# A change to a kernel

A Trainium2 kernel in raw Bass. Each change is traced through the code before it is run; then its result is given, and at the end why.

## The inputs

From the reference program:

~~~python
kernel_name = 'mk_gnn_resnorm_d1_gnn_r8_cb563f'
_drawn_inputs = setup_inputs
def setup_inputs(seed: int=0):
    np.random.seed(seed)
    _w = jnp.asarray
    def _rec_inputs():
        import jax
        import jax.numpy as jnp
        _gk = jax.random.key(seed)
        x = -0.0008691 + 1 * jax.random.normal(jax.random.fold_in(_gk, 1), (12500, 128), jnp.float32)
        _s = jax.random.randint(jax.random.fold_in(_gk, 2), (100000,), 0, 12500, jnp.int32)
        _d = jax.random.randint(jax.random.fold_in(_gk, 3), (100000,), 0, 12500, jnp.int32)
        _loop = jnp.arange(12500, dtype=jnp.int32)
        src = jnp.concatenate([_s, _d, _loop])
        dst = jnp.concatenate([_d, _s, _loop])
        _o = jnp.argsort(dst, stable=True)
        src = src[_o]
        dst = dst[_o]
        return (x, src, dst)
    x, src, dst = _rec_inputs()
    def _L0_gnn_setup():
        import jax, jax.numpy as jnp
        import numpy as np
        N_NODES = 1250
        N_EDGES = 80000
        D_IN = 128
        D_OUT = 128
        key = jax.random.key(seed)
        ks = jax.random.split(key, 8)
        x = jax.random.normal(ks[0], (N_NODES, D_IN), dtype=jnp.float32)
        edge_index = jax.random.randint(ks[1], (2, N_EDGES), 0, N_NODES, dtype=jnp.int64)
        batch = jnp.zeros((N_NODES,), dtype=jnp.int64)
        s_in = 1.0 / np.sqrt(D_IN)
        s_out = 1.0 / np.sqrt(D_OUT)
        W_lin = jax.random.uniform(ks[2], (D_OUT, D_IN), jnp.float32, -s_in, s_in)
        b_lin = jax.random.uniform(ks[3], (D_OUT,), jnp.float32, -s_in, s_in)
        W_gate = jax.random.uniform(ks[4], (1, D_IN), jnp.float32, -s_in, s_in)
        b_gate = jax.random.uniform(ks[5], (1,), jnp.float32, -s_in, s_in)
        W_out = jax.random.uniform(ks[6], (D_OUT, D_OUT), jnp.float32, -s_out, s_out)
        b_out = jax.random.uniform(ks[7], (D_OUT,), jnp.float32, -s_out, s_out)
        return {'x': x, 'edge_index': edge_index, 'batch': batch, 'W_lin': W_lin, 'b_lin': b_lin, 'W_gate': W_gate, 'b_gate': b_gate, 'W_out': W_out, 'b_out': b_out}
    _L0_gnn_all = _L0_gnn_setup()
    _L0_gnn_in = {k: v for k, v in _L0_gnn_all.items() if k in ('W_lin', 'b_lin', 'W_gate', 'b_gate', 'W_out', 'b_out')}
    del _L0_gnn_all
    return {'x': x, 'src': src, 'dst': dst, 'L0_gnn_W_lin': _L0_gnn_in['W_lin'], 'L0_gnn_b_lin': _L0_gnn_in['b_lin'], 'L0_gnn_W_gate': _L0_gnn_in['W_gate'], 'L0_gnn_b_gate': _L0_gnn_in['b_gate'], 'L0_gnn_W_out': _L0_gnn_in['W_out'], 'L0_gnn_b_out': _L0_gnn_in['b_out']}
def setup_inputs(seed=0):
    import zlib
    import numpy as np
    out = dict(_drawn_inputs(seed))
    spreads = {}
    factors = {}
    for name, (base, spread) in spreads.items():
        noise = np.random.default_rng([zlib.crc32(name.encode()), seed]).standard_normal(out[name].shape)
        drawn = base * np.exp(spread * noise) if base else spread * noise
        out[name] = jnp.asarray(drawn.astype(out[name].dtype))
    for name, factor in factors.items():
        out[name] = (out[name] * factor).astype(out[name].dtype)
    return out
~~~

## The kernel

This version passes the check below. Parts that the changes do not touch are left out, as marked.

~~~python
import numpy as np
import concourse.bass as bass
from concourse import mybir
from contextlib import ExitStack
F32 = mybir.dt.float32
BF16 = mybir.dt.bfloat16
I32 = mybir.dt.int32
ALU = mybir.AluOpType
ACT = mybir.ActivationFunctionType
AX = mybir.AxisListType
ENGINE = mybir.EngineType
P = 128
NODES, FEAT, EDGES = 12500, 128, 212500
BLOCKS = -(-NODES // P)
LAST_ROWS = NODES - (BLOCKS - 1) * P
DST_BITS, PLACE_BITS = 14, 8
BLOCK_SHIFT = DST_BITS + PLACE_BITS
KEY_BASE = 0x40000000
PAD_PLACE = 255
DST_MASK, PLACE_MASK = (1 << DST_BITS) - 1, (1 << PLACE_BITS) - 1
LAST_KEY = KEY_BASE | (BLOCKS - 1) << BLOCK_SHIFT | PAD_PLACE << DST_BITS
LOG_COLS, LOG_ROWS = 8, 7
BIG = 7
LOG_BIG = LOG_COLS + LOG_ROWS
LOG_KEYS = LOG_BIG + 3
BCOLS = 1 << LOG_COLS
COLS = BIG * BCOLS
KEYS = P * COLS
HALF = COLS // 2
BANK = 512
PARTS = [(0, 4), (4, 7)]
LAG = 2
MAIN_COLS = 1656
REST_ROWS, REST_COLS = 14, 38
PAD_AT = MAIN_COLS + REST_COLS
TAIL_ROWS = 16
LO, HI, HCOLS = 16, 7, 4
EDGE_COLS = 1696
HGROUPS = EDGE_COLS // HCOLS
T = 40
CHUNKS = 44
TILES = (EDGES + BLOCKS * (P - 1)) // P
BATCH = 4
NB = T // BATCH
EARLY = 4 * BATCH
WIDTH = FEAT + 1
ROW = FEAT + 2
NODE_ROWS, NODE_COLS = 125, 100
GATE_COLS = 10
NEG = -1.0e30
GB = 7
GROUPS = BLOCKS // GB
def check_shapes():
    assert P * MAIN_COLS + REST_ROWS * REST_COLS == EDGES and NODE_ROWS * NODE_COLS == NODES
    assert EARLY % BATCH == 0 and CHUNKS % 4 == 0 and (CHUNKS - 1) * T + EARLY < TILES <= CHUNKS * T and (CHUNKS + 1) * T * P < KEYS + TAIL_ROWS * P
    assert PAD_AT + BLOCKS <= COLS and PAD_AT <= EDGE_COLS <= COLS and PARTS[1][0] * BCOLS <= MAIN_COLS and HALF >= GB * FEAT and GB == 7
    assert LO * HI >= BLOCKS and BLOCKS % GB == 0 and GROUPS % 2 == 0
def as_float(bits):
    return float(np.array([bits], np.uint32).view(np.float32)[0])
def graph_attention(nc, x, src, dst, w_lin, b_lin, w_gate, b_gate, w_out, b_out, out):
    check_shapes()
    with ExitStack() as ctx:
        def sb(name, shape, dt=F32):
            return ctx.enter_context(nc.sbuf_tensor(name, shape, dt))
        def sem(name):
            return ctx.enter_context(nc.semaphore(name))
        table = nc.dram_tensor("node_table", (NODES, ROW), F32).ap()
        skeys = nc.dram_tensor("sorted_keys", (1 + KEYS + TAIL_ROWS * P,), I32).ap()
        rows_a, rows_b = sb("rows_a", [P, COLS]), sb("rows_b", [P, COLS])
        turn_a, turn_b = sb("turn_a", [P, COLS]), sb("turn_b", [P, COLS])
        src_i, dst_i = turn_a.ap().bitcast(I32), turn_b.ap().bitcast(I32)
        part_i = rows_b.ap().bitcast(I32)
        lohi_b = turn_b.ap().bitcast(BF16)
        nodes_sb = sb("nodes_sb", [P, 13000])
        node_rows = nodes_sb[0:NODE_ROWS, 0:NODE_COLS * ROW].rearrange("p (n f) -> p n f", f=ROW)
        sums = nodes_sb[:, 0:BLOCKS * WIDTH]
        arena = sb("arena", [P, 23 * EDGE_COLS // 2 + EDGE_COLS])
        onehot = arena[:, 0:23 * EDGE_COLS // 2].bitcast(BF16).rearrange("p (g c k) -> p g c k", c=LO + HI, k=HCOLS)
        part2_i = arena[:, 23 * EDGE_COLS // 2:23 * EDGE_COLS // 2 + EDGE_COLS].bitcast(I32)
        gathered_rows = [arena[:, k * T * ROW:(k + 1) * T * ROW].rearrange("p (t f) -> p t f", f=ROW) for k in range(2)]
        gate_prod = sb("gate_prod", [P, GATE_COLS, FEAT])
        gate_junk = sb("gate_junk", [P, FEAT])
        gate_sum = sb("gate_sum", [P, NODE_COLS])
        wg = sb("wg", [P, FEAT])
        bg = sb("bg", [P, 1])
        iota_i, iota_row = sb("iota_i", [P, P], I32), sb("iota_row", [P, P])
        part_idx_i, part_idx = sb("part_idx_i", [P, 1], I32), sb("part_idx", [P, 1])
        ident = sb("ident", [P, P])
# ... lines 89 to 131 left out
        def again(buf, k, width):
            return buf[:, k * HALF:k * HALF + GB * width].rearrange("p (c f) -> p c f", f=width)
        x_grp, y_grp, pooled = ([again(buf, k, FEAT) for k in range(2)] for buf in (rows_a, rows_b, turn_a))
        resid = [again(turn_b, k, FEAT) for k in range(2)]
        pooled_t = [arena[:, k * HALF:k * HALF + GB * P].rearrange("p (c f) -> p c f", f=P) for k in range(2)]
        free_at = 2 * T * ROW
        inv_den = arena[:, free_at:free_at + BLOCKS]
        ratio = arena[:, free_at + BLOCKS:free_at + 2 * BLOCKS]
        share = arena[:, free_at + 2 * BLOCKS:free_at + 8 * BLOCKS].rearrange("p (b k) -> p b k", k=6)
# ... lines 141 to 150 left out
        bank = [ctx.enter_context(nc.psum_tensor(f"bank{k}", [P, 512], F32)) for k in range(8)]
        hist_ps = bank[7][0:LO * HCOLS, 0:HI * HCOLS].rearrange("p (h k) -> p h k", k=HCOLS)
        count_ps = bank[6][:, 0:HI * LO]
        gate_rows = bank[4][0:T, 0:P]
        tile_block_ps, tile_pen_ps, tile_max_ps = bank[6][0:1, 256:256 + T], bank[6][0:1, 384:384 + T], bank[5][0:1, 128:128 + T]
        carry_ps = bank[5][0:T, 192:193]
        prep_ps = bank[6][:, 0:2 * T].rearrange("p (a t) -> p a t", a=2)
        expo_ps = bank[7][:, 0:2 * T].rearrange("p (a t) -> p a t", a=2)
        def tile_ps(slot):
            return bank[slot // 2][:, (slot % 2) * 256:(slot % 2) * 256 + WIDTH]
        src_loaded, dst_loaded, x_loaded, weights_loaded = sem("src_loaded"), sem("dst_loaded"), sem("x_loaded"), sem("weights_loaded")
        iotas_ready, consts_ready = sem("iotas_ready"), sem("consts_ready")
        prod_ready, prod_used, gates_ready, ones_ready = sem("prod_ready"), sem("prod_used"), sem("gates_ready"), sem("ones_ready")
        table_stored, keys_stored, zero_ready = sem("table_stored"), sem("keys_stored"), sem("zero_ready")
        onehots_ready, hist_ready, spread_ready, counts_ready = sem("onehots_ready"), sem("hist_ready"), sem("spread_ready"), sem("counts_ready")
        wo_turned, wo_copied, wc_ready, wc_copied = sem("wo_turned"), sem("wo_copied"), sem("wc_ready"), sem("wc_copied")
        bias_iota_ready, bias_split, bias_spread, bias_copied = sem("bias_iota_ready"), sem("bias_split"), sem("bias_spread"), sem("bias_copied")
# ... lines 168 to 173 left out
        rows_gathered = [sem(f"rows_gathered{k}") for k in range(2)]
        gather_buf_free, late_gathered = sem("gather_buf_free"), sem("late_gathered")
        gates_turned, run_max_done, tile_max_turned, carry_done, carry_turned = (
            sem("gates_turned"), sem("run_max_done"), sem("tile_max_turned"), sem("carry_done"), sem("carry_turned"))
# ... lines 178 to 195 left out
        def cols_of(g):
            return slice(PARTS[g][0] * BCOLS, PARTS[g][1] * BCOLS)
        def banks_of(k, back, g):
            lo, hi = PARTS[g][0] * BCOLS, PARTS[g][1] * BCOLS
            for n in range(2):
                at = lo + n * BANK
                yield bank[4 * back + 2 * g + n], at, min(BANK, hi - at), 4 * (k - LOG_COLS - 1) + 2 * back + n + 1
        def loop(engine, start, end):
            return nc.Fori(start, end, engines=[engine], hint_back_edge=True)
        block = ctx.enter_context(nc.Block())
        def group_of(a, g, parts):
            if parts == "whole":
                return a[bass.ds(g * GB * P, GB * P), :].rearrange("(c p) f -> p c f", p=P)
            if parts == "full":
                return a[g * GB * P:g * GB * P + (GB - 1) * P, :].rearrange("(c p) f -> p c f", p=P)
            return a[NODES - LAST_ROWS:NODES, :]
        @block.sync
        def _(sp):
            main, rest = slice(0, P * MAIN_COLS), slice(P * MAIN_COLS, EDGES)
            sp.dma_start(src_i[:, 0:MAIN_COLS], src[main].rearrange("(p n) -> p n", n=MAIN_COLS)).then_inc(src_loaded, 16)
            sp.wait_ge(blank_ready, 1)
            sp.dma_start(src_i[0:REST_ROWS, MAIN_COLS:PAD_AT], src[rest].rearrange("(p n) -> p n", n=REST_COLS)).then_inc(src_loaded, 16)
            sp.dma_start(dst_i[:, 0:MAIN_COLS], dst[main].rearrange("(p n) -> p n", n=MAIN_COLS)).then_inc(dst_loaded, 16)
            sp.dma_start(dst_i[0:REST_ROWS, MAIN_COLS:PAD_AT], dst[rest].rearrange("(p n) -> p n", n=REST_COLS)).then_inc(dst_loaded, 16)
            sp.dma_start(node_rows[:, :, 0:FEAT], x.rearrange("(p n) f -> p n f", n=NODE_COLS)).then_inc(x_loaded, 16)
            sp.wait_ge(gates_ready, 1)
            sp.wait_ge(ones_ready, 1)
            sp.dma_start(table.rearrange("(p n) f -> p n f", n=NODE_COLS), node_rows).then_inc(table_stored, 16)
            sp.wait_ge(zero_ready, 1)
            sp.dma_start(skeys[0:1].rearrange("(a n) -> a n", a=1), zero_key[:, :]).then_inc(keys_stored, 16)
            sp.dma_start(skeys[1 + KEYS:].rearrange("(p n) -> p n", n=P), iota_i[0:TAIL_ROWS, :]).then_inc(keys_stored, 16)
            def store_keys(g):
                sp.wait_ge(steps_done[g], all_steps)
                lo, hi = PARTS[g]
                sp.dma_start(skeys[1 + lo * P * BCOLS:1 + hi * P * BCOLS].rearrange("(b p c) -> p b c", p=P, c=BCOLS),
                             rows_a.ap().bitcast(I32)[:, cols_of(g)].rearrange("p (b c) -> p b c", c=BCOLS)).then_inc(part_stored[g], 16)
            def load_chunk(i, par):
                for shift in range(3):
                    sp.dma_start(k3[par][:, shift, :],
                                 skeys[bass.ds(i * (T * P) + shift, T * P)].rearrange("(t n) -> t n", n=P)).then_inc(k3_loaded[par], 16)
            store_keys(0)
            sp.wait_ge(keys_stored, 32)
            sp.wait_ge(part_stored[0], 16)
            load_chunk(0, 0)
# ... lines 240 to 247 left out
            load_chunk(CHUNKS - 1, 1)
            def load_x(g, par, last=False):
                if last:
                    sp.dma_start(x_grp[par][:, 0:GB - 1, :], group_of(x, g, "full")).then_inc(x_in[par], 16)
                    sp.dma_start(x_grp[par][0:LAST_ROWS, GB - 1, :], group_of(x, g, "rest")).then_inc(x_in[par], 16)
                else:
                    sp.dma_start(x_grp[par][:, :, :], group_of(x, g, "whole")).then_inc(x_in[par], 16)
            def store(g, par, last=False):
                sp.wait_ge(out_ready, g + 1)
                if last:
                    sp.dma_start(group_of(out, g, "full"), y_grp[par][:, 0:GB - 1, :]).then_inc(stored[par], 16)
                    sp.dma_start(group_of(out, g, "rest"), y_grp[par][0:LAST_ROWS, GB - 1, :]).then_inc(stored[par], 16)
                else:
                    sp.dma_start(group_of(out, g, "whole"), y_grp[par][:, :, :]).then_inc(stored[par], 16)
            def step(g, par, last=False):
                sp.wait_ge(y_used, g + 3)
                load_x(g + 2, par, last)
                store(g, par)
# ... lines 266 to 273 left out
            store(GROUPS - 1, 1, last=True)
            sp.wait_ge(stored[0], 16 * (GROUPS // 2))
            sp.wait_ge(stored[1], 16 * (GROUPS // 2 + 1))
            sp.wait_ge(table_stored, 16)
        @block.gpsimd
        def _(pool):
            pool.iota(iota_i[:, :], [[1, P]], base=0, channel_multiplier=0)
            pool.iota(part_idx_i[:, :], [[1, 1]], base=0, channel_multiplier=1)
            pool.iota(padkey_i[:, :], [[1, BLOCKS]], base=0, channel_multiplier=0)
            pool.iota(diag_i[:, :, :], [[-1, HCOLS], [-HCOLS, LO]], base=0, channel_multiplier=1)
            pool.drain().then_inc(iotas_ready, 1)
            pool.wait_ge(x_loaded, 16)
            pool.wait_ge(weights_loaded, 16 * 6)
            pool.memset(node_rows[:, :, FEAT:FEAT + 1], 1.0).then_inc(ones_ready, 1)
            for c in range(NODE_COLS // GATE_COLS):
                if c > 0:
                    pool.wait_ge(prod_used, c)
                pool.tensor_tensor(gate_prod[0:NODE_ROWS], node_rows[:, c * GATE_COLS:(c + 1) * GATE_COLS, 0:FEAT],
                                   wg[0:NODE_ROWS].unsqueeze(1).to_broadcast([NODE_ROWS, GATE_COLS, FEAT]),
                                   ALU.mult).then_inc(prod_ready, 1)
            pool.wait_ge(table_stored, 16)
            pool.memset(sums, 0.0).then_inc(sums_blank, 1)
            pool.wait_ge(hist_ready, 1)
            pool.iota(bias_at_i[:, :, :, :], [[-6, GB], [-1, 3], [1, 6 * GB]], base=0, channel_multiplier=-3)
            pool.drain().then_inc(bias_iota_ready, 1)
            def gather(par, tiles, gathered):
                for t in tiles:
                    pool.indirect_dma_start(out=gathered_rows[par][:, t, :], out_offset=None, in_=table[:, :],
                                            in_offset=bass.IndirectOffsetOnAxis(ap=gather_at[par][:, t:t + 1], axis=0)
                                            ).then_inc(gathered, 16)
            def gather_chunks(j, last=False):
                for c in range(4):
                    par = c % 2
                    pool.wait_ge(prep_copied, 4 * j + (c + 1))
                    pool.wait_ge(gather_buf_free, 4 * j + (c + 1))
                    pool.nop(nofuse=True)
                    early = EARLY if last and c == 3 else T
                    gather(par, range(early), rows_gathered[par])
                    gather(par, range(early, TILES - (CHUNKS - 1) * T if last and c == 3 else T), late_gathered)
            with loop(ENGINE.Pool, 0, CHUNKS // 4 - 1) as j:
                gather_chunks(j)
            gather_chunks(CHUNKS // 4 - 1, last=True)
            def pool_group(g, par):
                if not (isinstance(g, int) and g < 2):
                    pool.wait_ge(pooled_turned, g - 1)
                here = sums[:, bass.ds(g * GB * WIDTH, GB * WIDTH)].rearrange("p (c w) -> p c w", w=WIDTH)
                pool.tensor_tensor(pooled[par][:, :, :], here[:, :, 0:FEAT],
                                   inv_den[:, bass.ds(g * GB, GB)].unsqueeze(2).to_broadcast([P, GB, FEAT]),
                                   ALU.mult).then_inc(pooled_ready, 1)
            pool.wait_ge(dens_ready, 1)
            pool_group(0, 0)
            pool_group(1, 1)
            with loop(ENGINE.Pool, 1, GROUPS // 2) as j:
                pool_group(2 * j, 0)
                pool_group(2 * j + 1, 1)
        @block.scalar
        def _(act):
            act.dma_start(wg[:, :], w_gate.partition_broadcast(P)).then_inc(weights_loaded, 16)
            act.dma_start(bg[:, :], b_gate.rearrange("(a n) -> a n", a=1).partition_broadcast(P)).then_inc(weights_loaded, 16)
            act.dma_start(wl_sb[:, :], w_lin).then_inc(weights_loaded, 16)
            act.dma_start(wo_sb[:, :], w_out).then_inc(weights_loaded, 16)
            act.dma_start(bl_col[:, :], b_lin.rearrange("(n a) -> n a", a=1)).then_inc(weights_loaded, 16)
            act.dma_start(bias2[1:2, :], b_out.rearrange("(a n) -> a n", a=1)).then_inc(weights_loaded, 16)
            act.wait_ge(wo_turned, 1)
            act.activation(wo_t[:, :], bank[4][:, 0:P], ACT.Copy).then_inc(wo_copied, 1)
            act.wait_ge(wc_ready, 1)
            act.activation(wc_t[:, :], bank[5][:, 0:P], ACT.Copy)
            act.activation(bias2[0:1, :], bank[5][0:1, P:2 * P], ACT.Copy).then_inc(wc_copied, 1)
            act.wait_ge(weights_loaded, 16 * 6)
            for c in range(NODE_COLS // GATE_COLS):
                act.wait_ge(prod_ready, c + 1)
                for n in range(GATE_COLS):
                    at = c * GATE_COLS + n
                    last = act.activation(gate_junk[0:NODE_ROWS], gate_prod[0:NODE_ROWS, n, :], ACT.Copy,
                                          accum_out=gate_sum[0:NODE_ROWS, at:at + 1])
                    act.drain()
                act.drain().then_inc(prod_used, 1)
            act.activation(node_rows[:, :, FEAT + 1], gate_sum[0:NODE_ROWS, :], ACT.Identity,
                           bias=bg[0:NODE_ROWS, 0:1]).then_inc(gates_ready, 1)
            for k, back, g, _ in turning:
                into = rows_a if back else turn_a
                for ps, at, n, filled in banks_of(k, back, g):
                    act.wait_ge(turned[g], filled)
                    act.activation(into[:, at:at + n], ps[:, 0:n], ACT.Copy).then_inc(turn_copied[g], 1)
            def copy_prep(i, par):
                act.wait_ge(prep_turned, i + 1)
                act.activation(gather_at[par][:, :], prep_ps[:, 0, :], ACT.Copy)
                act.activation(place_t[par][:, :], prep_ps[:, 1, :], ACT.Copy)
                act.activation(offs[par][:, :], tile_block_ps, ACT.Copy)
                act.activation(tile_pen[par][:, :], tile_pen_ps, ACT.Copy)
                act.drain().then_inc(prep_copied, 1)
            def weigh(i, par, tiles=slice(0, T)):
                act.wait_ge(expo_turned, i + 1)
                act.activation(weights[par][:, :, tiles], expo_ps[:, :, tiles], ACT.Exp).then_inc(weights_ready, 1)
            copy_prep(0, 0)
            act.wait_ge(bias_spread, 1)
            for c, n in ((0, 4), (4, GB - 4)):
                last = act.activation(bias_of[:, c:c + n, :], bank[c // 4][0:6 * GB, 0:n * P].rearrange("p (c f) -> p c f", f=P), ACT.Copy)
            last.then_inc(bias_copied, 1)
            with loop(ENGINE.Activation, 0, CHUNKS // 2 - 1) as j:
                for par in range(2):
# ... lines 375 to 380 left out
            def copy_pooled(g, par):
                act.wait_ge(pooled_turned, g + 1)
                for c, n in ((0, 4), (4, GB - 4)):
                    act.activation(pooled_t[par][:, c:c + n, :], bank[2 * par + c // 4][:, 0:n * P].rearrange("p (c f) -> p c f", f=P), ACT.Copy)
                act.activation(share_t[par][:, :], bank[2 * par + 1][0:6 * GB, 3 * P:], ACT.Copy)
                act.drain().then_inc(pooled_copied, 1)
            def take_root(g, par):
                act.wait_ge(var_ready, g + 1)
                act.activation(std[par][:, :], mean_var[par][:, :, 1], ACT.Sqrt, bias=eps_col[:, 0:1]).then_inc(std_ready, 1)
# ... lines 390 to 402 left out
            def step(g, par, stores, more=True):
                take_root(g, par)
                if more:
                    copy_pooled(g + 2, par)
                normalise(g, par, stores)
# ... lines 408 to 415 left out
        def _(pe):
# ... lines 417 to 432 left out
            for k, back, g, steps in turning:
# ... lines 434 to 438 left out
                for ps, at, n, _ in banks_of(k, back, g):
                    for q in range(0, n, P):
                        last = pe.transpose(ps[:, q:q + P], from_[:, at + q:at + q + P], ident[:, :])
                    last.then_inc(turned[g], 1)
            pe.drain().then_inc(gather_buf_free, 2)
            def turn_prep(i):
                pe.wait_ge(prep_done, i + 1)
                if not (isinstance(i, int) and i == 0):
                    pe.wait_ge(prep_copied, i)
                pe.nop(nofuse=True)
                pe.transpose(prep_ps[:, 0, :], dst_f[:, :], ident[0:T, 0:T])
                pe.transpose(prep_ps[:, 1, :], place_f[:, :], ident[0:T, 0:T])
                pe.transpose(tile_block_ps, sums_at[:, :], ident[0:T, 0:T])
            def turn_pen(i, par):
                pe.transpose(tile_pen_ps, pen_tile[par][:, P - 1:P], ident[0:T, 0:T]).then_inc(prep_turned, 1)
            turn_prep(0)
            turn_pen(0, 0)
            pe.wait_ge(bias_split, 1)
            for c in range(GB):
                for k in range(3):
                    last = pe.matmul(bank[c // 4][0:6 * GB, (c % 4) * P:(c % 4 + 1) * P], lhsT=bias_at[:, c, k, :],
                                     rhs=bias_parts[:, k, :], start=k == 0, stop=k == 2)
            last.then_inc(bias_spread, 1)
            pe.wait_ge(bias_copied, 1)
            def turn_softmax(i, par, n=T):
                pe.nop(nofuse=True)
                pe.transpose(gate_rows[0:n], gathered_rows[par][:, 0:n, FEAT + 1], ident[:, :]).then_inc(gates_turned, 1)
                pe.wait_ge(run_max_done, i + 1)
                pe.nop(nofuse=True)
                pe.transpose(tile_max_ps[:, 0:n], run_max[0:n, P - 1:P], ident[0:n, 0:n]).then_inc(tile_max_turned, 1)
                pe.wait_ge(carry_done, i + 1)
                pe.nop(nofuse=True)
                pe.transpose(carry_ps[0:n], carry[0:1, 0:n], ident[0:1, 0:1]).then_inc(carry_turned, 1)
                pe.wait_ge(expo_done, i + 1)
                pe.nop(nofuse=True)
                pe.transpose(expo_ps[:, 0, 0:n], expo[0:n, 0, :], ident[0:n, 0:n])
                pe.transpose(expo_ps[:, 1, 0:n], expo[0:n, 1, :], ident[0:n, 0:n]).then_inc(expo_turned, 1)
            def sum_tiles(i, par, batches):
                for b in batches:
                    pe.wait_ge(spread_done, i * NB + (b + 1))
                    pe.wait_ge(sums_added, i * T + (b + 1) * BATCH)
                    for u in range(BATCH):
                        slot = (b % 2) * BATCH + u
                        last = pe.matmul(tile_ps(slot), lhsT=spread[:, slot, :],
                                         rhs=gathered_rows[par][:, b * BATCH + u, 0:WIDTH], start=True, stop=True)
                    last.then_inc(tiles_summed, 1)
            with loop(ENGINE.PE, 0, CHUNKS // 2 - 1) as j:
                for par in range(2):
                    i = 2 * j + par
                    turn_prep(i + 1)
                    turn_pen(i + 1, 1 - par)
                    pe.wait_ge(rows_gathered[par], 16 * T * j + 16 * T)
                    turn_softmax(i, par)
                    sum_tiles(i, par, range(NB))
                    pe.drain().then_inc(gather_buf_free, 1)
            turn_prep(CHUNKS - 1)
            turn_pen(CHUNKS - 1, 1)
            pe.wait_ge(rows_gathered[0], 16 * T * (CHUNKS // 2))
            turn_softmax(CHUNKS - 2, 0)
            sum_tiles(CHUNKS - 2, 0, range(NB))
            pe.wait_ge(rows_gathered[1], 16 * T * (CHUNKS // 2 - 1) + 16 * EARLY)
            turn_softmax(CHUNKS - 1, 1, EARLY)
            sum_tiles(CHUNKS - 1, 1, range(EARLY // BATCH))
            pe.wait_ge(late_gathered, 16 * (TILES - (CHUNKS - 1) * T - EARLY))
            turn_softmax(CHUNKS, 1)
            sum_tiles(CHUNKS - 1, 1, range(EARLY // BATCH, NB))
            def turn_pooled(g, par):
                pe.wait_ge(pooled_ready, g + 1)
                if g >= 2:
                    pe.wait_ge(pooled_copied, g - 1)
                for c in range(GB):
                    pe.transpose(bank[2 * par + c // 4][:, (c % 4) * P:(c % 4 + 1) * P], pooled[par][:, c, :], ident[:, :])
                if g == 0:
                    pe.wait_ge(share_ready, 1)
                pe.transpose(bank[2 * par + 1][0:6 * GB, 3 * P:], share[:, g * GB:(g + 1) * GB, :].rearrange("p c k -> p (c k)"),
                             ident[:, :]).then_inc(pooled_turned, 1)
            def project(g, par):
                pe.wait_ge(pooled_copied, g + 1)
                pe.wait_ge(y_used, g + 1)
                for c in range(GB):
                    to = bank[4 + 2 * par + c // 4][:, (c % 4) * P:(c % 4 + 1) * P]
                    pe.matmul(to, lhsT=pooled_t[par][:, c, :], rhs=wc_t[:, :], start=True, stop=False)
                    last = pe.matmul(to, lhsT=share_t[par][:, :], rhs=bias_of[:, c, :], start=False, stop=True)
                last.then_inc(y_ready, 1)
            turn_pooled(0, 0)
            turn_pooled(1, 1)
# ... lines 525 to 529 left out
        def _(dve):
            dve.memset(zero_key[:, :], 0).then_inc(zero_ready, 1)
            dve.memset(turn_a[:, MAIN_COLS:EDGE_COLS], as_float(0x7FFF0000))
            dve.memset(turn_b[:, MAIN_COLS:EDGE_COLS], 0.0)
# ... lines 534 to 579 left out
            def prepare(i, j_uses, par):
                dve.wait_ge(k3_loaded[par], j_uses * 48 + 48)
                own = k3[par][:, 1, :]
                dve.tensor_scalar(node_i[:, :, :], k3[par][:, :, :], DST_BITS, None, ALU.logical_shift_right)
                dve.tensor_scalar(dst_r[:, :], own, DST_MASK, None, ALU.bitwise_and)
                dve.tensor_scalar(place_r[:, :], own, DST_BITS, PLACE_MASK, ALU.logical_shift_right, ALU.bitwise_and)
                dve.tensor_scalar(prev_place_i[:, :], k3[par][:, 0, 0:1], DST_BITS, PLACE_MASK, ALU.logical_shift_right, ALU.bitwise_and)
                dve.tensor_scalar(block_i[:, :], k3[par][:, 1, 0:1], BLOCK_SHIFT, 127, ALU.logical_shift_right, ALU.bitwise_and)
                dve.drain().then_inc(k3_used, 1)
                if not (isinstance(i, int) and i == 0):
                    dve.wait_ge(prep_turned, i)
                dve.tensor_copy(node_f[:, :, :], node_i[:, :, :])
                dve.tensor_copy(dst_f[:, :], dst_r[:, :])
                dve.tensor_copy(place_f[:, :], place_r[:, :])
                dve.tensor_copy(prev_place[par][:, :], prev_place_i[:, :])
                dve.tensor_scalar(sums_at[:, :], block_i[:, :], float(WIDTH), None, ALU.mult)
                dve.drain()
                dve.tensor_scalar(pen_tile[par][:, :], node_f[:, 1, :], node_f[:, 0, 0:1], NEG, ALU.not_equal, ALU.mult)
                dve.tensor_tensor(differs[:, :, :], node_f[:, 1:2, :].to_broadcast([T, 2, P]), node_f[:, 0:3:2, :], ALU.not_equal)
                dve.drain()
                dve.tensor_scalar(pen[par][:, :, :], differs[:, :, :], NEG, None, ALU.mult)
                dve.tensor_scalar(goes_on[par][:, :], pen_tile[par][:, 0:1], 0.0, None, ALU.is_equal)
                dve.drain().then_inc(prep_done, 1)
            rows, turns = (rows_a, rows_b), (turn_a, turn_b)
            done = [0, 0]
            def after_last(g):
                if done[g]:
                    dve.wait_ge(steps_done[g], done[g])
            def step_ends(g, ins):
                ins.then_inc(steps_done[g], 1)
                done[g] += 1
            def exchange_mirrored(g, a, b, k):
                va, vb = (v[:, cols_of(g)].rearrange("p (a t j) -> p a t j", t=2, j=1 << (k - 1)) for v in (a, b))
                after_last(g)
                dve.tensor_tensor(vb[:, :, 0, :], va[:, :, 0, :], va[:, :, 1, ::-1], ALU.min)
                step_ends(g, dve.tensor_tensor(vb[:, :, 1, :], va[:, :, 0, ::-1], va[:, :, 1, :], ALU.max))
            def exchange(g, a, b, s):
                va, vb = (v[:, cols_of(g)].rearrange("p (a t j) -> p a t j", t=2, j=1 << s) for v in (a, b))
                after_last(g)
                dve.tensor_tensor(vb[:, :, 0, :], va[:, :, 0, :], va[:, :, 1, :], ALU.min)
                step_ends(g, dve.tensor_tensor(vb[:, :, 1, :], va[:, :, 0, :], va[:, :, 1, :], ALU.max))
# ... lines 621 to 632 left out
            def sign_of(k, n):
                return 1 if k == LOG_KEYS or n >> (k - LOG_BIG) & 1 else -1
# ... lines 635 to 649 left out
            def short_phases(g):
                n = 0
                for k in range(1, LOG_COLS):
                    for s in reversed(range(k)):
                        if s == k - 1:
                            exchange_mirrored(g, rows[n % 2], rows[1 - n % 2], k)
                        else:
                            exchange(g, rows[n % 2], rows[1 - n % 2], s)
                        n += 1
                assert n % 2 == 0
            def sort_step(g, k, kind, n):
                if kind == "signs":
                    set_signs(g, k)
                elif kind == "big":
                    exchange_big(g, rows[n % 2], rows[1 - n % 2], k - LOG_BIG - 1 - n)
                elif kind == "turned":
                    if n == 0:
                        dve.wait_ge(turn_copied[g], 4 * (k - LOG_COLS - 1) + 2)
                    exchange(g, turns[n % 2], turns[1 - n % 2], min(k - LOG_COLS, LOG_ROWS) - 1 - n)
                else:
                    if n == 0 and k > LOG_COLS:
                        dve.wait_ge(turn_copied[g], 4 * (k - LOG_COLS - 1) + 4)
                    if k == LOG_COLS and n == 0:
                        exchange_mirrored(g, rows[0], rows[1], k)
                    else:
                        exchange(g, rows[n % 2], rows[1 - n % 2], LOG_COLS - 1 - n)
            def by_turns(steps, lag):
                for n in range(len(steps) + lag):
                    if n < len(steps):
                        sort_step(0, *steps[n])
                    if n >= lag:
                        sort_step(1, *steps[n - lag])
# ... lines 682 to 700 left out
            def kinds(k, lengths):
                return [(k, kind, n) for kind, length in lengths for n in range(length)]
            def in_rows(k):
                return kinds(k, (("rows", LOG_COLS),)) + kinds(k + 1, (("signs", 1), ("big", max(0, k + 1 - LOG_BIG))))
# ... lines 705 to 728 left out
                sort_step(1, *step)
            assert done == [all_steps, all_steps]
            dve.wait_ge(sums_blank, 1)
            dve.drain().then_inc(sums_added, 2 * BATCH)
            def softmax(i, par, n=T):
                dve.wait_ge(gates_turned, i + 1)
                dve.tensor_tensor_scan(run_max[0:n, :], pen[par][0:n, 0, :], gate_rows[0:n], NEG, ALU.add, ALU.max)
                dve.drain().then_inc(run_max_done, 1)
                dve.wait_ge(tile_max_turned, i + 1)
                dve.tensor_tensor_scan(carry[0:1, 1:n + 1], tile_pen[par][:, 0:n], tile_max_ps[:, 0:n], carry[0:1, 0:1], ALU.add, ALU.max)
                dve.drain().then_inc(carry_done, 1)
                dve.wait_ge(carry_turned, i + 1)
                dve.tensor_copy(carry_col[0:n, :], carry_ps[0:n])
                if n == T:
                    dve.tensor_copy(carry[0:1, 0:1], carry[0:1, T:T + 1])
                dve.drain()
                dve.scalar_tensor_tensor(run_max2[0:n, :], pen_tile[par][0:n, :], carry_col[0:n, 0:1], run_max[0:n, :], ALU.add, ALU.max)
                dve.drain()
                dve.tensor_tensor_scan(seg_max[0:n, ::-1], pen[par][0:n, 1, ::-1], run_max2[0:n, ::-1], NEG, ALU.add, ALU.max)
                dve.drain()
                dve.tensor_tensor(expo[0:n, 0, :], gate_rows[0:n], seg_max[0:n, :], ALU.subtract)
                dve.scalar_tensor_tensor(drop[0:n, :], carry_col[0:n, :], seg_max[0:n, 0:1], goes_on[par][0:n, :], ALU.subtract, ALU.mult)
                dve.drain()
                dve.tensor_scalar(expo[0:n, 1, :], iota_row[0:n, :], prev_place[par][0:n, 0:1], drop[0:n, 0:1], ALU.is_equal, ALU.mult)
                dve.drain().then_inc(expo_done, 1)
            def spread_tile(par, t, slot):
                return dve.tensor_scalar(spread[:, slot, :], iota_row[:, :], place_t[par][:, t:t + 1],
                                         weights[par][:, 0, t:t + 1], ALU.is_equal, ALU.mult)
            def add_tile(i, par, t, slot, at_col):
                here = sums[:, bass.ds(at_col, WIDTH)]
                dve.wait_ge(sums_added, i * T + (t + 2 * BATCH))
                dve.scalar_tensor_tensor(here, here, weights[par][:, 1, t:t + 1], tile_ps(slot), ALU.mult, ALU.add).then_inc(sums_added, 1)
            dve.wait_ge(bias_iota_ready, 1)
            dve.tensor_scalar(bias_at[:, :, :, :], bias_at_i[:, :, :, :], 0.0, None, ALU.is_equal)
# ... lines 763 to 775 left out
            def add_tiles(i, softmaxes, par, batches):
                dve.wait_ge(weights_ready, softmaxes)
                dve.wait_ge(prep_copied, i + 1)
                dve.nop(nofuse=True)
                at_cols = {}
                first, end = batches[0], batches[-1] + 1
                for b in range(first, end + 2):
                    if b < end and (b - first) % 2 == 0:
                        n = min(2, end - b) * BATCH
                        got = nc.values_load_multi_w_load_instructions(
                            offs[par][0:1, b * BATCH:b * BATCH + n], engines=[mybir.EngineType.DVE], min_val=0,
                            max_val=(BLOCKS - 1) * WIDTH, skip_runtime_bounds_check_because="a block times the width")[1]
                        at_cols.update({b * BATCH + k: got[k] for k in range(n)})
                    if b >= first + 2:
                        dve.wait_ge(tiles_summed, i * NB + (b - 1))
                    for u in range(BATCH):
                        slot = (b % 2) * BATCH + u
                        if b < end:
                            ins = spread_tile(par, b * BATCH + u, slot)
                            if u == BATCH - 1:
                                ins.then_inc(spread_done, 1)
                        if b >= first + 2:
                            t = (b - 2) * BATCH + u
                            add_tile(i, par, t, slot, at_cols[t])
            with loop(ENGINE.DVE, 0, CHUNKS // 2 - 1) as j:
                for par in range(2):
                    i = 2 * j + par
                    prepare(i + 1, j + par, 1 - par)
                    softmax(i, par)
                    add_tiles(i, i + 1, par, range(NB))
            prepare(CHUNKS - 1, CHUNKS // 2 - 1, 1)
            softmax(CHUNKS - 2, 0)
            add_tiles(CHUNKS - 2, CHUNKS - 1, 0, range(NB))
            softmax(CHUNKS - 1, 1, EARLY)
            add_tiles(CHUNKS - 1, CHUNKS, 1, range(EARLY // BATCH))
            softmax(CHUNKS, 1)
            add_tiles(CHUNKS - 1, CHUNKS + 1, 1, range(EARLY // BATCH, NB))
            dve.drain()
            dens = sums.rearrange("p (b w) -> p b w", w=WIDTH)[:, :, FEAT]
# ... lines 815 to 822 left out
            dve.drain().then_inc(y_used, 2)
            def add_x(g, par, x_count, peeled=None):
                dve.wait_ge(x_in[par], x_count)
                dve.wait_ge(y_ready, g + 1)
                for c, n in ((0, 4), (4, GB - 4)):
                    if peeled != "first":
                        dve.wait_ge(normalised, 2 * g - 3 + c // 4)
                    ps = bank[4 + 2 * par + c // 4][:, 0:n * P].rearrange("p (c f) -> p c f", f=P)
                    dve.tensor_tensor(resid[par][:, c:c + n, :], ps, x_grp[par][:, c:c + n, :], ALU.add)
                dve.drain().then_inc(y_used, 1)
            def measure(g, par):
                for c in range(GB):
                    dve.bn_stats(stats[:, c, :], resid[par][:, c, :])
                dve.drain()
                for c in range(GB):
                    dve.bn_aggr(mean_var[par][:, c, :], stats[:, c, :])
                dve.drain().then_inc(var_ready, 1)
            def scale_and_shift(g, par):
                dve.wait_ge(std_ready, g + 1)
                dve.reciprocal(inv_std[par][:, :], std[par][:, :])
                dve.drain()
                dve.scalar_tensor_tensor(shift[par][:, :], mean_var[par][:, :, 0], -1.0, inv_std[par][:, :], ALU.mult, ALU.mult)
                dve.drain().then_inc(norm_ready, 1)
            def step(g, par, x_count, peeled=None):
                add_x(g, par, x_count, peeled)
                if not (isinstance(g, int) and g == 0):
                    scale_and_shift(g - 1, 1 - par)
                measure(g, par)
# ... lines 851 to 858 left out
_INS = ['x', 'src', 'dst', 'L0_gnn_W_lin', 'L0_gnn_b_lin', 'L0_gnn_W_gate', 'L0_gnn_b_gate', 'L0_gnn_W_out', 'L0_gnn_b_out']
def kernel(**inputs):
# ... lines 861 to 864 left out
    for name in _INS:
        a = np.ascontiguousarray(inputs[name])
        arrays[f"in_{name}"] = a
        args.append(nc.dram_tensor(f"in_{name}", a.shape, mybir.dt.from_np(a.dtype), kind="ExternalInput").ap())
    out = nc.dram_tensor("out_0", (NODES, FEAT), F32, kind="ExternalOutput").ap()
# ... lines 870 to 873 left out
~~~

## The check

Each version is built for the chip and then run in the instruction-level simulator with its race detector on. The run must end, and the outputs must be finite and agree with the reference within bounds. A version can fail by a data race, a semaphore race, a deadlock, NaN or inf, wrong values, a read of memory that it has not written, or a refusal by the build. The simulator fills memory that was never written with NaN and refuses most reads of bytes that still belong to an earlier tile.

## Change 1, to the kernel above

~~~diff
--- before.py
+++ after.py
@@ -44,14 +44,11 @@
 NB = T // BATCH
 EARLY = 4 * BATCH
 WIDTH = FEAT + 1
-ROW = FEAT + 2
-NODE_ROWS, NODE_COLS = 125, 100
-GATE_COLS = 10
 NEG = -1.0e30
 GB = 7
 GROUPS = BLOCKS // GB
 def check_shapes():
-    assert P * MAIN_COLS + REST_ROWS * REST_COLS == EDGES and NODE_ROWS * NODE_COLS == NODES
+    assert P * MAIN_COLS + REST_ROWS * REST_COLS == EDGES
     assert EARLY % BATCH == 0 and CHUNKS % 4 == 0 and (CHUNKS - 1) * T + EARLY < TILES <= CHUNKS * T and (CHUNKS + 1) * T * P < KEYS + TAIL_ROWS * P
     assert PAD_AT + BLOCKS <= COLS and PAD_AT <= EDGE_COLS <= COLS and PARTS[1][0] * BCOLS <= MAIN_COLS and HALF >= GB * FEAT and GB == 7
     assert LO * HI >= BLOCKS and BLOCKS % GB == 0 and GROUPS % 2 == 0
@@ -64,23 +61,19 @@
             return ctx.enter_context(nc.sbuf_tensor(name, shape, dt))
         def sem(name):
             return ctx.enter_context(nc.semaphore(name))
-        table = nc.dram_tensor("node_table", (NODES, ROW), F32).ap()
         skeys = nc.dram_tensor("sorted_keys", (1 + KEYS + TAIL_ROWS * P,), I32).ap()
         rows_a, rows_b = sb("rows_a", [P, COLS]), sb("rows_b", [P, COLS])
         turn_a, turn_b = sb("turn_a", [P, COLS]), sb("turn_b", [P, COLS])
         src_i, dst_i = turn_a.ap().bitcast(I32), turn_b.ap().bitcast(I32)
         part_i = rows_b.ap().bitcast(I32)
         lohi_b = turn_b.ap().bitcast(BF16)
-        nodes_sb = sb("nodes_sb", [P, 13000])
-        node_rows = nodes_sb[0:NODE_ROWS, 0:NODE_COLS * ROW].rearrange("p (n f) -> p n f", f=ROW)
-        sums = nodes_sb[:, 0:BLOCKS * WIDTH]
+        sums = sb("sums", [P, BLOCKS * WIDTH]).ap()
         arena = sb("arena", [P, 23 * EDGE_COLS // 2 + EDGE_COLS])
         onehot = arena[:, 0:23 * EDGE_COLS // 2].bitcast(BF16).rearrange("p (g c k) -> p g c k", c=LO + HI, k=HCOLS)
         part2_i = arena[:, 23 * EDGE_COLS // 2:23 * EDGE_COLS // 2 + EDGE_COLS].bitcast(I32)
-        gathered_rows = [arena[:, k * T * ROW:(k + 1) * T * ROW].rearrange("p (t f) -> p t f", f=ROW) for k in range(2)]
-        gate_prod = sb("gate_prod", [P, GATE_COLS, FEAT])
-        gate_junk = sb("gate_junk", [P, FEAT])
-        gate_sum = sb("gate_sum", [P, NODE_COLS])
+        gathered_rows = [arena[:, k * T * WIDTH:(k + 1) * T * WIDTH].rearrange("p (t f) -> p t f", f=WIDTH) for k in range(2)]
+        gate_terms = arena[:, 14000:14000 + T * WIDTH].rearrange("p (t f) -> p t f", f=WIDTH)
+        gates = sb("gates", [P, T])
         wg = sb("wg", [P, FEAT])
         bg = sb("bg", [P, 1])
         iota_i, iota_row = sb("iota_i", [P, P], I32), sb("iota_row", [P, P])
@@ -134,7 +127,7 @@
         x_grp, y_grp, pooled = ([again(buf, k, FEAT) for k in range(2)] for buf in (rows_a, rows_b, turn_a))
         resid = [again(turn_b, k, FEAT) for k in range(2)]
         pooled_t = [arena[:, k * HALF:k * HALF + GB * P].rearrange("p (c f) -> p c f", f=P) for k in range(2)]
-        free_at = 2 * T * ROW
+        free_at = 2 * T * WIDTH
         inv_den = arena[:, free_at:free_at + BLOCKS]
         ratio = arena[:, free_at + BLOCKS:free_at + 2 * BLOCKS]
         share = arena[:, free_at + 2 * BLOCKS:free_at + 8 * BLOCKS].rearrange("p (b k) -> p b k", k=6)
@@ -151,17 +144,17 @@
         bank = [ctx.enter_context(nc.psum_tensor(f"bank{k}", [P, 512], F32)) for k in range(8)]
         hist_ps = bank[7][0:LO * HCOLS, 0:HI * HCOLS].rearrange("p (h k) -> p h k", k=HCOLS)
         count_ps = bank[6][:, 0:HI * LO]
-        gate_rows = bank[4][0:T, 0:P]
+        gate_rows, wg_ps = bank[4][0:T, 0:P], bank[4][:, 256:256 + FEAT]
         tile_block_ps, tile_pen_ps, tile_max_ps = bank[6][0:1, 256:256 + T], bank[6][0:1, 384:384 + T], bank[5][0:1, 128:128 + T]
         carry_ps = bank[5][0:T, 192:193]
         prep_ps = bank[6][:, 0:2 * T].rearrange("p (a t) -> p a t", a=2)
         expo_ps = bank[7][:, 0:2 * T].rearrange("p (a t) -> p a t", a=2)
         def tile_ps(slot):
             return bank[slot // 2][:, (slot % 2) * 256:(slot % 2) * 256 + WIDTH]
-        src_loaded, dst_loaded, x_loaded, weights_loaded = sem("src_loaded"), sem("dst_loaded"), sem("x_loaded"), sem("weights_loaded")
+        src_loaded, dst_loaded, weights_loaded = sem("src_loaded"), sem("dst_loaded"), sem("weights_loaded")
         iotas_ready, consts_ready = sem("iotas_ready"), sem("consts_ready")
-        prod_ready, prod_used, gates_ready, ones_ready = sem("prod_ready"), sem("prod_used"), sem("gates_ready"), sem("ones_ready")
-        table_stored, keys_stored, zero_ready = sem("table_stored"), sem("keys_stored"), sem("zero_ready")
+        gates_found, ones_ready, bias_placed = sem("gates_found"), sem("ones_ready"), sem("bias_placed")
+        keys_stored, zero_ready = sem("keys_stored"), sem("zero_ready")
         onehots_ready, hist_ready, spread_ready, counts_ready = sem("onehots_ready"), sem("hist_ready"), sem("spread_ready"), sem("counts_ready")
         wo_turned, wo_copied, wc_ready, wc_copied = sem("wo_turned"), sem("wo_copied"), sem("wc_ready"), sem("wc_copied")
         bias_iota_ready, bias_split, bias_spread, bias_copied = sem("bias_iota_ready"), sem("bias_split"), sem("bias_spread"), sem("bias_copied")
@@ -217,10 +210,6 @@
             sp.dma_start(src_i[0:REST_ROWS, MAIN_COLS:PAD_AT], src[rest].rearrange("(p n) -> p n", n=REST_COLS)).then_inc(src_loaded, 16)
             sp.dma_start(dst_i[:, 0:MAIN_COLS], dst[main].rearrange("(p n) -> p n", n=MAIN_COLS)).then_inc(dst_loaded, 16)
             sp.dma_start(dst_i[0:REST_ROWS, MAIN_COLS:PAD_AT], dst[rest].rearrange("(p n) -> p n", n=REST_COLS)).then_inc(dst_loaded, 16)
-            sp.dma_start(node_rows[:, :, 0:FEAT], x.rearrange("(p n) f -> p n f", n=NODE_COLS)).then_inc(x_loaded, 16)
-            sp.wait_ge(gates_ready, 1)
-            sp.wait_ge(ones_ready, 1)
-            sp.dma_start(table.rearrange("(p n) f -> p n f", n=NODE_COLS), node_rows).then_inc(table_stored, 16)
             sp.wait_ge(zero_ready, 1)
             sp.dma_start(skeys[0:1].rearrange("(a n) -> a n", a=1), zero_key[:, :]).then_inc(keys_stored, 16)
             sp.dma_start(skeys[1 + KEYS:].rearrange("(p n) -> p n", n=P), iota_i[0:TAIL_ROWS, :]).then_inc(keys_stored, 16)
@@ -274,7 +263,6 @@
             store(GROUPS - 1, 1, last=True)
             sp.wait_ge(stored[0], 16 * (GROUPS // 2))
             sp.wait_ge(stored[1], 16 * (GROUPS // 2 + 1))
-            sp.wait_ge(table_stored, 16)
         @block.gpsimd
         def _(pool):
             pool.iota(iota_i[:, :], [[1, P]], base=0, channel_multiplier=0)
@@ -282,23 +270,16 @@
             pool.iota(padkey_i[:, :], [[1, BLOCKS]], base=0, channel_multiplier=0)
             pool.iota(diag_i[:, :, :], [[-1, HCOLS], [-HCOLS, LO]], base=0, channel_multiplier=1)
             pool.drain().then_inc(iotas_ready, 1)
-            pool.wait_ge(x_loaded, 16)
-            pool.wait_ge(weights_loaded, 16 * 6)
-            pool.memset(node_rows[:, :, FEAT:FEAT + 1], 1.0).then_inc(ones_ready, 1)
-            for c in range(NODE_COLS // GATE_COLS):
-                if c > 0:
-                    pool.wait_ge(prod_used, c)
-                pool.tensor_tensor(gate_prod[0:NODE_ROWS], node_rows[:, c * GATE_COLS:(c + 1) * GATE_COLS, 0:FEAT],
-                                   wg[0:NODE_ROWS].unsqueeze(1).to_broadcast([NODE_ROWS, GATE_COLS, FEAT]),
-                                   ALU.mult).then_inc(prod_ready, 1)
-            pool.wait_ge(table_stored, 16)
             pool.memset(sums, 0.0).then_inc(sums_blank, 1)
             pool.wait_ge(hist_ready, 1)
+            for par in range(2):
+                pool.memset(gathered_rows[par][:, :, FEAT:WIDTH], 1.0)
+            pool.drain().then_inc(ones_ready, 1)
             pool.iota(bias_at_i[:, :, :, :], [[-6, GB], [-1, 3], [1, 6 * GB]], base=0, channel_multiplier=-3)
             pool.drain().then_inc(bias_iota_ready, 1)
             def gather(par, tiles, gathered):
                 for t in tiles:
-                    pool.indirect_dma_start(out=gathered_rows[par][:, t, :], out_offset=None, in_=table[:, :],
+                    pool.indirect_dma_start(out=gathered_rows[par][:, t, 0:FEAT], out_offset=None, in_=x[:, :],
                                             in_offset=bass.IndirectOffsetOnAxis(ap=gather_at[par][:, t:t + 1], axis=0)
                                             ).then_inc(gathered, 16)
             def gather_chunks(j, last=False):
@@ -340,16 +321,8 @@
             act.activation(wc_t[:, :], bank[5][:, 0:P], ACT.Copy)
             act.activation(bias2[0:1, :], bank[5][0:1, P:2 * P], ACT.Copy).then_inc(wc_copied, 1)
             act.wait_ge(weights_loaded, 16 * 6)
-            for c in range(NODE_COLS // GATE_COLS):
-                act.wait_ge(prod_ready, c + 1)
-                for n in range(GATE_COLS):
-                    at = c * GATE_COLS + n
-                    last = act.activation(gate_junk[0:NODE_ROWS], gate_prod[0:NODE_ROWS, n, :], ACT.Copy,
-                                          accum_out=gate_sum[0:NODE_ROWS, at:at + 1])
-                    act.drain()
-                act.drain().then_inc(prod_used, 1)
-            act.activation(node_rows[:, :, FEAT + 1], gate_sum[0:NODE_ROWS, :], ACT.Identity,
-                           bias=bg[0:NODE_ROWS, 0:1]).then_inc(gates_ready, 1)
+            act.wait_ge(hist_ready, 1)
+            act.activation(gate_terms[:, :, FEAT], bg[:, 0:1].to_broadcast([P, T]), ACT.Copy).then_inc(bias_placed, 1)
             for k, back, g, _ in turning:
                 into = rows_a if back else turn_a
                 for ps, at, n, filled in banks_of(k, back, g):
@@ -460,9 +433,11 @@
                                      rhs=bias_parts[:, k, :], start=k == 0, stop=k == 2)
             last.then_inc(bias_spread, 1)
             pe.wait_ge(bias_copied, 1)
+            pe.wait_ge(ones_ready, 1)
             def turn_softmax(i, par, n=T):
+                pe.wait_ge(gates_found, i + 1)
                 pe.nop(nofuse=True)
-                pe.transpose(gate_rows[0:n], gathered_rows[par][:, 0:n, FEAT + 1], ident[:, :]).then_inc(gates_turned, 1)
+                pe.transpose(gate_rows[0:n], gates[:, 0:n], ident[:, :]).then_inc(gates_turned, 1)
                 pe.wait_ge(run_max_done, i + 1)
                 pe.nop(nofuse=True)
                 pe.transpose(tile_max_ps[:, 0:n], run_max[0:n, P - 1:P], ident[0:n, 0:n]).then_inc(tile_max_turned, 1)
@@ -487,19 +462,15 @@
                     i = 2 * j + par
                     turn_prep(i + 1)
                     turn_pen(i + 1, 1 - par)
-                    pe.wait_ge(rows_gathered[par], 16 * T * j + 16 * T)
                     turn_softmax(i, par)
                     sum_tiles(i, par, range(NB))
                     pe.drain().then_inc(gather_buf_free, 1)
             turn_prep(CHUNKS - 1)
             turn_pen(CHUNKS - 1, 1)
-            pe.wait_ge(rows_gathered[0], 16 * T * (CHUNKS // 2))
             turn_softmax(CHUNKS - 2, 0)
             sum_tiles(CHUNKS - 2, 0, range(NB))
-            pe.wait_ge(rows_gathered[1], 16 * T * (CHUNKS // 2 - 1) + 16 * EARLY)
             turn_softmax(CHUNKS - 1, 1, EARLY)
             sum_tiles(CHUNKS - 1, 1, range(EARLY // BATCH))
-            pe.wait_ge(late_gathered, 16 * (TILES - (CHUNKS - 1) * T - EARLY))
             turn_softmax(CHUNKS, 1)
             sum_tiles(CHUNKS - 1, 1, range(EARLY // BATCH, NB))
             def turn_pooled(g, par):
@@ -729,7 +700,16 @@
                 sort_step(1, *step)
             assert done == [all_steps, all_steps]
             dve.wait_ge(sums_blank, 1)
+            dve.wait_ge(bias_placed, 1)
+            dve.wait_ge(weights_loaded, 16 * 6)
+            dve.tensor_copy(wg_ps, wg[:, :])
             dve.drain().then_inc(sums_added, 2 * BATCH)
+            def find_gates(par, at, n):
+                dve.tensor_tensor(gate_terms[:, at:at + n, 0:FEAT], gathered_rows[par][:, at:at + n, 0:FEAT],
+                                  wg_ps.unsqueeze(1).to_broadcast([P, n, FEAT]), ALU.mult)
+                dve.drain()
+                dve.tensor_reduce(gates[:, at:at + n], gate_terms[:, at:at + n, :], AX.X, ALU.add)
+                dve.drain().then_inc(gates_found, 1)
             def softmax(i, par, n=T):
                 dve.wait_ge(gates_turned, i + 1)
                 dve.tensor_tensor_scan(run_max[0:n, :], pen[par][0:n, 0, :], gate_rows[0:n], NEG, ALU.add, ALU.max)
@@ -801,13 +781,21 @@
                 for par in range(2):
                     i = 2 * j + par
                     prepare(i + 1, j + par, 1 - par)
+                    dve.wait_ge(rows_gathered[par], 16 * T * j + 16 * T)
+                    find_gates(par, 0, T)
                     softmax(i, par)
                     add_tiles(i, i + 1, par, range(NB))
             prepare(CHUNKS - 1, CHUNKS // 2 - 1, 1)
+            dve.wait_ge(rows_gathered[0], 16 * T * (CHUNKS // 2))
+            find_gates(0, 0, T)
             softmax(CHUNKS - 2, 0)
             add_tiles(CHUNKS - 2, CHUNKS - 1, 0, range(NB))
+            dve.wait_ge(rows_gathered[1], 16 * T * (CHUNKS // 2 - 1) + 16 * EARLY)
+            find_gates(1, 0, EARLY)
             softmax(CHUNKS - 1, 1, EARLY)
             add_tiles(CHUNKS - 1, CHUNKS, 1, range(EARLY // BATCH))
+            dve.wait_ge(late_gathered, 16 * (TILES - (CHUNKS - 1) * T - EARLY))
+            find_gates(1, EARLY, T - EARLY)
             softmax(CHUNKS, 1)
             add_tiles(CHUNKS - 1, CHUNKS + 1, 1, range(EARLY // BATCH, NB))
             dve.drain()
~~~

### Trace

1. The hunks, in order.
- Constants: `ROW`, `NODE_ROWS`, `NODE_COLS` and `GATE_COLS` go.
- Buffers: `table`, `nodes_sb` and the gate product buffers go. `sums` becomes its own tensor. `gathered_rows` narrows to 129 columns. `gate_terms` (arena 14000 on) and `gates` are new.
- `free_at` becomes `2 * T * WIDTH`. `wg_ps` is bank 4, columns 256:384.
- Semaphores: `x_loaded`, `prod_*`, `gates_ready` and `table_stored` go. `gates_found` and `bias_placed` come.
- SP: the x load, the waits on `gates_ready` and `ones_ready`, the table store and the last wait go.
- Pool: gate products go, ones columns are set after `hist_ready`, and gathers read `x`.
- ACT: the gate sums go. `gate_terms[:, :, FEAT]` gets the bias.
- PE: waits `ones_ready` once and `gates_found` per softmax. The gather waits move to DVE.
- DVE: copies `wg` to PSUM and runs `find_gates` before each softmax.

2. Arena extents. The arena has 19504 + 1696 = 21200 floats. The gather buffers are 0:5160 and 5160:10320. `inv_den`, `ratio` and `share` run from 10320 to 10320 + 8*98 = 11104. `gate_terms` is 14000:19160. These are disjoint, and `gate_terms` stops before `part2_i` at 19504. `pooled_t` ends at 896 + 896 = 1792. `sums` needs 98*129 = 12642 floats, less than the old 13000. Views on the lines left out cannot be placed.

3. Does the early arena write hit the one-hots? Pool waits `hist_ready` before the ones columns, and ACT waits `hist_ready` before `gate_terms[:, :, FEAT]`. The increment is on a PE line left out, which also guards Pool's later work. ACT's new wait stands after `wc_copied` and before the turning copies. ACT's printed stream up to there builds no one-hots, so no cycle appears in the printed lines.

4. The bias column: ACT waits `weights_loaded` at 96 before reading `bg`, and DVE waits `bias_placed` before the first reduce. `find_gates` overwrites only columns 0:128, so column 128 stays. The reduce takes `[P, n, 129]` to `[P, n]`, giving the dot product plus bias. A drain stands between the multiply and the reduce.

5. `wg_ps`. DVE may write fp32 to PSUM. The multiply has one PSUM input and one in SBUF, which the Trainium skill's PSUM page permits. Is bank 4 idle at the copy? The turned-back data of group 0 uses bank 4, and DVE waited `turn_copied[g]` at the `+ 4` value before the row steps. ACT's reads and the PE writes before them are over.

6. Bank 4 in the chunk loop. For i = 0 DVE reads `wg_ps`, drains and raises `gates_found` to 1, and only then does PE transpose into `gate_rows`. DVE waits `gates_turned` at 1, so it cannot start the read for i = 1 while that transpose runs. The transpose writes columns 0:128, so `wg_ps` data stay: a cleared written-bit erases no data. Tile sums use banks 0 to 3. This closes.

7. Gathers and reuse. At i = 0 DVE waits `rows_gathered[0]` at 640. At i = 21 (j = 10, par 1) it waits for 640*10 + 640 = 7040. At i = 42 it waits for 640*22 = 14080. The last chunk waits 640*21 + 256 = 13696, then the late wait is 16*(1757 - 1720 - 16) = 336, which matches 21 late gathers. Tiles 37 to 39 hold chunk 41's finite rows. PE reads the same rows only after `gates_found`, and frees the buffer after its drain. Pool's next gather is therefore behind DVE's read as well.

8. `gates` and counts. `find_gates` runs 42 + 1 + 1 + 1 = 45 times. `turn_softmax(CHUNKS, 1)` waits for 45. The partial calls fill columns 0:16 and 16:40. DVE rewrites `gates` only after `gates_turned` for the earlier transpose. No deadlock or stale read appears.

9. Ones columns: Pool drains before `ones_ready`, PE waits for it before any `sum_tiles`, and DMA writes only 0:128. `x[:, :]` has 12500 rows, the same range as the removed table, with row stride 128. `sums` is cleared on Pool and DVE waits `sums_blank` before `sums_added`.

10. SP's removed waits. One remaining DMA reads a Pool product: `sp.dma_start(skeys[1 + KEYS:]..., iota_i[0:TAIL_ROWS, :])`. Its writer is `pool.iota(iota_i[:, :], ...)`, signalled by `pool.drain().then_inc(iotas_ready, 1)`. What ordered them before? SP waited `ones_ready`, whose memset follows that drain on Pool, and `gates_ready`, which depends on `prod_ready`. Both waits are deleted, and `ones_ready` now goes to PE.

11. What does SP still wait for before this read? `blank_ready` at 1, then `zero_ready` at 1. `zero_ready` comes from DVE's first instruction, `dve.memset(zero_key[:, :], 0)`, with no wait ahead of it. It says nothing of Pool. The increment of `blank_ready` lies on DVE lines left out. The printed start of DVE goes straight to the two blanking memsets of `turn_a` and `turn_b`, which need no iota. If the signal follows those memsets, no edge reaches `iota_i`. If DVE first waited `iotas_ready`, the edge would exist, and the printed lines do not settle that.

12. Could another path order it? The preceding SP loads only increment `src_loaded` and `dst_loaded`, which SP does not wait for. The later wait on `keys_stored` comes after the read. So the printed code holds no edge from the iota to the DMA. The likely schedule still has the small iota finish first, so values could look right while the detector finds the pair unordered.

13. Final weighing. Bank 4, the gather counts and the reuse chains close. The one fault found is the `iota_i` read by SP's DMA, unordered against Pool's write once the `ones_ready` and `gates_ready` waits are gone. It rests on `blank_ready` not standing behind `iotas_ready`, which its purpose suggests but no printed line proves. The forecast is a data race on `iota_i`, with substantial room for a pass.

Verdict before the run: it fails with a data race (chance of passing: 42 in 100).

### Result

The version failed with a data race.

~~~text
RaceCondition: Single-core race (core 0)
READ(iota_i) without proper synchronization with prior op WRITE(iota_i) which is Pool instruction #6, but this READ is only synchronized with Pool instructions through #4. The current op is SDMA packets on HWDGE queue of SP (qSPDynamicHW) engines 0,1,2,3,4,5,6,7,8,9,10,11,12,13,14,15 (#5 on engine 0).
Prior Instruction I-196 :  PL Iota out=[dt.int32@iota_i_set:[[128, 128], [1, 128]]] pattern=[[1, 128]] base=0 channel_multiplier=0 
Current Instruction I-59 :  SP DMACopy out=[dt.int32@sorted_keys_set+229377:[[128, 16], [1, 128]]] in=[dt.int32@iota_i_set:[[128, 16], [1, 128]]] queue=qSPDynamicHW mode=Copy oob_is_err=True cce_op=AluOpType.bypass single_packet=False ant_dge_precooked=True  update:S[keys_stored]+=16
~~~

## Trying a fix

Step 10 found it. The message's READ is the SP copy of 16 rows of `iota_i` into `sorted_keys` at 229377, and its WRITE is Pool's first iota, instruction #6, while SP is ordered only through #4. A wait on `iotas_ready` in front of that copy supplies the edge.

~~~diff
--- before.py
+++ after.py
@@ -213,4 +213,5 @@
             sp.wait_ge(zero_ready, 1)
             sp.dma_start(skeys[0:1].rearrange("(a n) -> a n", a=1), zero_key[:, :]).then_inc(keys_stored, 16)
+            sp.wait_ge(iotas_ready, 1)
             sp.dma_start(skeys[1 + KEYS:].rearrange("(p n) -> p n", n=P), iota_i[0:TAIL_ROWS, :]).then_inc(keys_stored, 16)
             def store_keys(g):
~~~

Pool raises `iotas_ready` once, by a drain behind all four iotas, with no wait in front of them, so SP's new wait ends and covers the write of `iota_i`. No count and no space changes. The risk is a second fault that the early stop hid, in the arena's views on left-out lines, in bank 4 around `wg_ps`, or in the narrowed gather rows; the printed chains there close. Chance of passing: 72 in 100.

The patched version passed the check.

The run confirms that the added wait closes the race and that nothing else in change 1 fails the check; the patched version was not run on a chip. It cures the fault, with less order than the two deleted SP waits gave. It gives up only the overlap of SP's tail copy and later SP work with Pool's four iotas.

## Why change 1 failed

Engines are unsynchronized, so a read on one engine's queue of data that another engine wrote needs a semaphore edge, as the Trainium skill's overview says. Before the change SP's waits on `ones_ready` and `gates_ready` carried that edge, since both signals came after Pool's drain behind the iotas.

A chip has the same missing order, so the tail could receive stale bytes. Whether that hurts the output is open: the last chunk, `load_chunk(CHUNKS - 1, 1)`, ends at index 225281, before the tail, and the other load lines are partly left out.

The trace in hindsight. Steps 10 to 12 decided it: they named both accesses, the two deleted waits and the missing edge. The result settles the doubt of step 11: `blank_ready` does not order SP behind the iota. That step rested on left-out DVE lines, and step 3 rested on a left-out `hist_ready` increment. Recounted and found right: 1757 tiles, waits of 7040, 14080, 13696 and 336, 45 gate calls, and the arena end at 21200.

To carry over. When a change deletes waits, list them and, for each later access on that engine, and on engines that its later signals release, check whether a deleted wait carried its order transitively and whether another edge still does; here two waits for unrelated work on the node table also ordered a DMA's read of an iota.
